# A change to a kernel

A Trainium2 kernel in raw Bass. Each change is traced through the code before it is run; then its result is given, and at the end why.

## The inputs

From the reference program:

~~~python
kernel_name = 'mk_seq_preln_d1_jaxref_r4_785af5'
~~~

The reference program's inputs, by name, type and shape:

~~~text
L0_attn_x: float32 [32, 512, 256]
L0_attn_Wq: float32 [256, 256]
L0_attn_Wk: float32 [256, 256]
L0_attn_Wv: float32 [256, 256]
L0_attn_Wu: float32 [256, 256]
L0_attn_bu: float32 [256]
L0_ffn_W_r: float32 [256, 256]
L0_ffn_W_k: float32 [256, 256]
L0_ffn_W_v: float32 [256, 256]
L0_ffn_mu_r: float32 [256]
L0_ffn_mu_k: float32 [256]
~~~

## The kernel

This version passes the check below. Parts that the changes do not touch are left out, as marked.

~~~python
from contextlib import ExitStack
import concourse.bass as bass
from concourse import mybir
ALU = mybir.AluOpType
ACT = mybir.ActivationFunctionType
AX = mybir.AxisListType
F32 = mybir.dt.float32
F32R = mybir.dt.float32r
BF16 = mybir.dt.bfloat16
P = 128
B, T, C = 32, 512, 256
H, D = 16, 16
HALF = D // 2
CB = C // P
TC = T // P
GH = 4
NG = H // GH
# ... lines 18 to 26 stand in the diff
FIRST, LAST = -3, B + 1
LOOP_FROM, LOOP_PAIRS = 2, 13
CONSTS = 7
LOOP_TO = LOOP_FROM + 2 * LOOP_PAIRS
class Seq:
    def __init__(self, add, i=None):
        self.add, self.i = add, i
    def plus(self, d):
        return Seq(self.add + d, self.i)
    def active(self):
        return self.i is not None or 0 <= self.add < B
    def index(self, eng):
        return self.add if self.i is None else eng.snap(self.i * 2 + self.add)
    def has(self, per, n):
        return self.i is not None or per * self.add + n > 0
    def count(self, per, n):
        if self.i is None:
            return min(max(per * self.add + n, 0), per * B)
# ... lines 45 to 51 stand in the diff
        def sem(name):
            return ctx.enter_context(nc.semaphore(name))
        ident = sb("ident", [P, P])
        WEIGHTS = ("q", "k", "v", "u", "r", "fk", "fv")
        w_hi = {n: sb("w_hi_" + n, [P, CB, C], F32R) for n in WEIGHTS}
        w_lo = {n: sb("w_lo_" + n, [P, CB, C], F32R) for n in WEIGHTS}
        cos_sb = sb("cos_sb", [P, T])
        sin_sb = sb("sin_sb", [P, T])
# ... lines 60 to 67 stand in the diff
        xnT_hi = sb("xnT_hi", [P, CB, T], F32R)
        xnT_lo = sb("xnT_lo", [P, CB, T], F32R)
        stats1 = sb("stats1", [P, TC, 6])
        mv1 = sb("mv1", [P, TC, 2])
        rs1 = sb("rs1", [P, TC])
        nm1 = sb("nm1", [P, TC])
# ... lines 74 to 84 stand in the diff
        y = [sb(f"y{n}", [P, TC, C]) for n in range(2)]
        yn = sb("yn", [P, TC, C])
        ynT = sb("ynT", [P, CB, T + 1])
        sums = ynT[:, 0, 1:T + 1]
        stats2 = sb("stats2", [P, TC, 6])
        mv2 = sb("mv2", [P, TC, 2])
        rs2 = sb("rs2", [P, TC])
        nm2 = sb("nm2", [P, TC])
        ve2 = sb("ve2", [P, TC])
        mean2 = sb("mean2", [P, TC])
        mixT = yn[:, :, :].rearrange("p (o c) d -> p o (c d)", o=CB)
        xrT = sb("xrT", [P, CB, T])
        r_hi = sb("r_hi", [P, CB, T], F32R)
        r_lo = sb("r_lo", [P, CB, T], F32R)
        f_hi = sb("f_hi", [P, CB, T], F32R)
        f_lo = sb("f_lo", [P, CB, T], F32R)
        gate = sb("gate", [P, TC, C])
        st_ps = ctx.enter_context(nc.psum_tensor("st_ps", [P, 2, T], F32))
        s_ps = ctx.enter_context(nc.psum_tensor("s_ps", [P, 2, T], F32))
        pv_ps = ctx.enter_context(nc.psum_tensor("pv_ps", [P, 2, T], F32))
        d_ps = ctx.enter_context(nc.psum_tensor("d_ps", [P, 2, T], F32))
        w_qk_in, w_in, c_in, ident_ok, const_ok = sem("w_qk_in"), sem("w_in"), sem("c_in"), sem("ident_ok"), sem("const_ok")
        wT_ready, w_hi_done, wT_done = sem("wT_ready"), sem("w_hi_done"), sem("wT_done")
        x_in, xres_in, parts_out, stack_in = sem("x_in"), sem("xres_in"), sem("parts_out"), sem("stack_in")
        mrow_in, attn_in, out_stored = sem("mrow_in"), sem("attn_in"), sem("out_stored")
        st_ready, s_ready, pv_done = sem("st_ready"), sem("s_ready"), sem("pv_done")
        xT_ready, qk_ready, v_ready = sem("xT_ready"), sem("qk_ready"), sem("v_ready")
# ... lines 112 to 118 stand in the diff
        f_hi_done, f_lo_done = sem("f_hi_done"), sem("f_lo_done")
        a_hi_done, a_lo_done = sem("a_hi_done"), sem("a_lo_done")
        relu_done, tanh_done = sem("relu_done"), sem("tanh_done")
        max_done, msplit = sem("max_done"), sem("msplit")
        ln1_stat, ln2_stat = sem("ln1_stat"), sem("ln2_stat")
        ln1_scale, ln2_scale = sem("ln1_scale"), sem("ln2_scale")
# ... lines 125 to 142 stand in the diff
        BANK = {job: k % 2 for job, k in NUMBER.items()}
        DENSE = ["O1", "V0", "V1", "XT", "WU0", "WU1", "Q0", "Q1", "YT", "K0", "K1", "FK0", "FK1", "R0", "R1", "O0"]
        MAX_T = {1: (0, 1), 5: (0, 2), 9: (0, 3), 13: (1, 0)}
        def bank_reader(b, n):
            while True:
                n -= 2
                if n < 0:
                    n += len(JOBS)
                    b = b.plus(-1)
                if b.i is None and b.add < FIRST:
                    return None
                _, d, _, done, per, k = JOBS[n]
                if b.plus(d).active():
                    return done, b.plus(d).count(per, k)
        def weight_bank(w):
            return (d_ps, st_ps, s_ps, pv_ps)[w // 2][:, w % 2, :]
        def steps(eng, body, first=FIRST):
            for b in range(first, LOOP_FROM):
                body(Seq(b), b % 2)
            with eng.Fori(0, LOOP_PAIRS) as i:
                for par in range(2):
                    body(Seq(LOOP_FROM + par, i), par)
            for b in range(LOOP_TO, LAST + 1):
# ... lines 166 to 174 stand in the diff
            sp.dma_start(xn[:, :, :], x[0].rearrange("(c p) d -> p c d", p=P)).then_inc(x_in, 16)
            for w, src in enumerate((wq, wk, wv, wu, w_r, w_k, w_v)):
                sp.dma_start(probs[:, w // GH, w % GH, :].rearrange("p (o c) -> p o c", o=CB),
                             src.rearrange("(o p) c -> p o c", p=P)).then_inc(w_qk_in if w < 2 else w_in, 16)
            sp.dma_start(cos_sb[:, :], cos_t).then_inc(c_in, 16)
            sp.dma_start(sin_sb[:, :], sin_t).then_inc(c_in, 16)
            sp.dma_start(bu_sb[:, :], bu.rearrange("(a c) -> a c", a=1).to_broadcast([P, C])).then_inc(c_in, 16)
            for n, mu in enumerate((mu_r, mu_k)):
                for o in range(CB):
                    sp.dma_start(mu_sb[:, n, o:o + 1],
                                 mu[o * P:(o + 1) * P].rearrange("(p a) -> p a", a=1)).then_inc(c_in, 16)
            def carry_wait(b):
                if b.i is not None:
                    sp.sem_inc(sp_passed, 1)
            def step(b, par):
                def store_out():
                    s = b.plus(-2)
                    if s.active():
                        n = s.index(sp)
                        sp.wait_ge(out_done, s.count(2, 2))
                        carry_wait(b)
                        sp.dma_start(out[n].rearrange("(c p) d -> p c d", p=P),
                                     gate[:, :, :]).then_inc(out_stored, 16)
                def load_stacks(go):
# ... lines 199 to 201 left out
                    if go == 0:
                        sp.wait_ge(parts_out, s.count(32, 32))
                        carry_wait(b)
# ... lines 205 to 218 stand in the diff
                    sp.wait_ge(attn_done, s.count(4, g + 1))
                    carry_wait(b)
                    if g == 0:
# ... lines 222 to 239 stand in the diff
                        if b.plus(-2).has(2, 2):
                            sp.wait_ge(out_done, b.plus(-2).count(2, 2))
                        carry_wait(b)
                        sp.dma_start(y[par][:, :, :], x[n].rearrange("(c p) d -> p c d", p=P)).then_inc(xres_in, 16)
                def load_x():
                    s = b.plus(3)
                    if s.active():
                        n = s.index(sp)
                        sp.wait_ge(xT_ready, b.plus(2).count(2, 2))
                        carry_wait(b)
                        sp.dma_start(xn[:, :, :], x[n].rearrange("(c p) d -> p c d", p=P)).then_inc(x_in, 16)
                def store_parts(s, half, t):
# ... lines 252 to 261 stand in the diff
                store_parts(b.plus(1), 1 - par, 1)
                load_stacks(0)
                load_x()
# ... lines 265 to 272 left out
                store_parts(b.plus(2), par, 0)
            steps(sp, step, FIRST + 1)
            sp.wait_ge(out_stored, 16 * B)
        @block.gpsimd
        def _(pool):
# ... lines 278 to 282 left out
            nc.gpsimd.memset(mhalf[:, :], -0.5).then_inc(const_ok, 1)
            pool.wait_ge(const_ok, 1)
            def step(b, par):
                def finish():
                    s = b.plus(-2)
                    if s.active():
                        for n in range(2):
                            pool.wait_ge(gated, s.count(2, n + 1))
                            t = gate[:, 2 * n:2 * n + 2, :]
                            nc.gpsimd.tensor_tensor(t, t, y[par][:, 2 * n:2 * n + 2, :], ALU.add).then_inc(out_done, 1)
                def add_bu():
                    s = b.plus(-1)
                    if s.active():
                        pool.wait_ge(xres_in, s.count(16, 16))
                        nc.gpsimd.tensor_tensor(y[1 - par][:, :, :], y[1 - par][:, :, :],
                                                bu_sb[:, :].rearrange("p (a c) -> p a c", a=1)
                                                .to_broadcast([P, TC, C]), ALU.add).then_inc(bu_added, 1)
                def rope_mults(t, r):
                    s = b.plus(2)
                    if s.active() and not first(s):
# ... lines 303 to 310 stand in the diff
                                                    ALU.mult).then_inc(rope_step, 1)
                        else:
                            pool.wait_ge(rope_step, s.count(12, k))
# ... lines 314 to 318 left out
                def rope_sums(t):
                    s = b.plus(2)
                    if s.active() and not first(s):
                        pool.wait_ge(rope_step, s.count(12, 6 * t + 3))
                        nc.gpsimd.tensor_tensor(rot[:, t, 1, :], rot[:, t, 1, :], rope_t[:, 0, :],
                                                ALU.add).then_inc(rope_step, 1)
# ... lines 325 to 340 stand in the diff
                    if s.active():
                        pool.wait_ge(ynT_done, s.count(2, o + 1))
                        if s.plus(-1).has(2, o + 1):
                            pool.wait_ge(r_lo_done, s.plus(-1).count(2, o + 1))
                        nc.gpsimd.tensor_tensor(xrT[:, o, :], ynT[:, o, 1:T + 1], ynT[:, o, 0:T],
                                                ALU.subtract).then_inc(diff_done, 1)
                def low_r(o):
                    s = b.plus(-1)
                    if s.active():
                        pool.wait_ge(r_hi_done, s.count(2, o + 1))
                        nc.gpsimd.tensor_tensor(r_lo[:, o, :], xrT[:, o, :], r_hi[:, o, :],
                                                ALU.subtract).then_inc(r_lo_done, 1)
                def low_a(o):
                    s = b.plus(-1)
                    if s.active():
                        pool.wait_ge(a_hi_done, s.count(2, o + 1))
                        nc.gpsimd.tensor_tensor(f_lo[:, o, :], attnT[:, o, :], f_hi[:, o, :],
                                                ALU.subtract).then_inc(a_lo_done, 1)
                def low_f(k, o):
                    s = b.plus(-1)
                    if s.active():
                        pool.wait_ge(f_hi_done, s.count(4, 2 * k + o + 1))
                        nc.gpsimd.tensor_tensor(f_lo[:, o, :], mixT[:, o, :], f_hi[:, o, :],
                                                ALU.subtract).then_inc(f_lo_done, 1)
# ... lines 365 to 374 left out
                        pool.wait_ge(relu_done, s.count(2, o + 1))
                        nc.gpsimd.tensor_tensor(mixT[:, o, :], mixT[:, o, :], mixT[:, o, :], ALU.mult).then_inc(ksq_done, 1)
# ... lines 377 to 383 stand in the diff
                rope_mults(0, 0)
                rope_mults(0, 1)
# ... lines 386 to 391 left out
                low_r(0)
                rope_mults(1, 1)
# ... lines 394 to 416 stand in the diff
        def _(act):
            def step(b, par):
                def v_evac(n):
                    s = b.plus(1)
                    if s.active():
                        act.wait_ge(v_ready, s.count(2, n + 1))
                        if b.plus(-1).has(UNITS, UNITS):
                            act.wait_ge(pv_done, b.plus(-1).count(UNITS, UNITS))
                        nc.scalar.activation(
                            v_ext[1 - par][:, 2 * n:2 * n + 2, 0:H * VW].rearrange("p c (h d) -> p c h d", h=H)[:, :, :, 0:D],
                            d_ps[:, BANK["V", n], :].rearrange("p (c h d) -> p c h d", c=2, h=H), ACT.Copy).then_inc(v_done, 1)
                def xT_evac(n):
                    s = b.plus(2)
                    if s.active():
                        act.wait_ge(xT_ready, s.count(2, n + 1))
                        if s.plus(-1).has(2, 2):
                            act.wait_ge(v_ready, s.plus(-1).count(2, 2))
                        nc.scalar.activation(xnT_hi[:, n, :], d_ps[:, BANK["XT", n], :], ACT.Copy).then_inc(xnT_done, 1)
                def yT_evac(n):
                    s = b.plus(-1)
                    if s.active():
                        act.wait_ge(yT_ready, s.count(2, n + 1))
                        if s.plus(-1).has(4, 4):
                            act.wait_ge(shift_done, s.plus(-1).count(4, 4))
                        if b.has(NG, 1):
                            act.wait_ge(attn_done, b.count(NG, 1))
                        nc.scalar.activation(ynT[:, n, 1:T + 1], d_ps[:, BANK["YT", n], :], ACT.Copy).then_inc(ynT_done, 1)
                def norm1(c):
# ... lines 445 to 449 left out
                def norm2(n):
                    s = b.plus(-1)
                    if s.active():
                        act.wait_ge(ln2_scale, s.count(4, 2 * n + 2))
                        if s.plus(-1).has(4, 4):
                            act.wait_ge(f_lo_done, s.plus(-1).count(4, 4))
                        for c in (2 * n, 2 * n + 1):
                            nc.scalar.activation(yn[:, c, :], y[1 - par][:, c, :], ACT.Identity, scale=rs2[:, c:c + 1],
                                                 bias=nm2[:, c:c + 1]).then_inc(yn_done, 1)
                def qk_evac(t, r):
                    s = b.plus(2)
                    if s.active():
                        act.wait_ge(qk_ready, s.count(4, 2 * t + r + 1))
                        if s.has(12, 6 * t):
                            act.wait_ge(rope_step, s.count(12, 6 * t))
                        nc.scalar.activation(rope_t[:, r, :], d_ps[:, BANK["QK"[t], r], :],
                                             ACT.Copy).then_inc(qk_done, 1)
                def high(t):
# ... lines 468 to 480 stand in the diff
                        act.wait_ge(k_ready, s.count(2, n + 1))
                        act.wait_ge(f_lo_done, s.count(4, n + 1))
                        nc.scalar.activation(mixT[:, n, :], d_ps[:, BANK["FK", n], :], ACT.Relu).then_inc(relu_done, 1)
                def high_r(o):
                    s = b.plus(-1)
                    if s.active():
                        act.wait_ge(shift_done, s.count(4, 3 + o))
                        if s.plus(-1).has(2, 2):
                            act.wait_ge(r_ready, s.plus(-1).count(2, 2))
                        nc.scalar.activation(r_hi[:, o, :], xrT[:, o, :], ACT.Copy).then_inc(r_hi_done, 1)
                def high_a(o):
                    s = b.plus(-1)
                    if s.active():
                        act.wait_ge(attn_in, s.count(64 * NG, 64 * 2 * (o + 1)))
                        if s.plus(-1).has(2, 2):
                            act.wait_ge(o_ready, s.plus(-1).count(2, 2))
                        nc.scalar.activation(f_hi[:, o, :], attnT[:, o, :], ACT.Copy).then_inc(a_hi_done, 1)
                def high_f(k, o):
# ... lines 499 to 507 left out
                    nc.scalar.activation(f_hi[:, o, :], mixT[:, o, :], ACT.Copy).then_inc(f_hi_done, 1)
                def tanh(n):
                    s = b.plus(-1)
                    if s.active():
                        act.wait_ge(r_ready, s.count(2, n + 1))
                        if s.has(16, 0):
# ... lines 514 to 520 stand in the diff
                          (6, 0): [(norm2, 0)], (6, 3): [(qk_evac, 0, 0)],
                          (7, 2): [(norm2, 1)], (7, 3): [(qk_evac, 0, 1)], (8, 2): [(yT_evac, 0)],
                          (8, 3): [(yT_evac, 1)], (9, 3): [(qk_evac, 1, 0)], (10, 0): [(high_f, 0, 0)],
                          (10, 1): [(high_f, 0, 1)], (11, 1): [(high, 0)], (10, 3): [(qk_evac, 1, 1)],
# ... lines 525 to 535 stand in the diff
                            n = GH * u + j
                            act.wait_ge(st_ready, b.count(SCORES, n + 1))
                            if j == 0:
                                if b.has(UNITS, u - SLOTS + 1):
                                    act.wait_ge(pv_done, b.count(UNITS, u - SLOTS + 1))
                            nc.scalar.activation(probs[:, u % SLOTS, j, :], st_ps[:, n % 2, :], ACT.Exp,
                                                 scale=float(D) ** -0.5).then_inc(exp_done, 1)
                        for f, *args in extras.get((u, j), []):
# ... lines 544 to 546 left out
        def _(dve):
            def turned_weight(w, name):
                dve.wait_ge(wT_ready, w + 1)
                src = weight_bank(w).rearrange("p (o i c) -> p o i c", o=CB, i=CB)
                scale = 0.5 if name == "fv" else 1.0
                def places(tile):
                    for o in range(CB):
                        for i in range(CB):
                            if name in ("q", "k"):
                                yield (src[:, o, i, :].rearrange("p (h i r) -> p r i h", i=HALF, r=2),
                                       tile[:, i, :].rearrange("p (r i h) -> p r i h", r=2, h=H)[:, :, :, o * 8:o * 8 + 8])
                            else:
                                yield src[:, o, i, :], tile[:, i, o * P:(o + 1) * P]
                for block, dst in places(w_hi[name]):
                    nc.vector.tensor_scalar(dst, block, scale, None, ALU.mult).then_inc(w_hi_done, 1)
                dve.wait_ge(w_hi_done, 4 * w + 4)
                for (block, dst), (_, high) in zip(places(w_lo[name]), places(w_hi[name])):
                    for r in range(2) if name in ("q", "k") else (slice(None),):
                        ins = nc.vector.scalar_tensor_tensor(out=dst[:, r], in0=block[:, r], scalar=scale,
                                                             in1=high[:, r], op0=ALU.mult, op1=ALU.subtract)
# ... lines 567 to 595 stand in the diff
                    blocks = sums.rearrange("p (k r) -> p k r", r=32)
                    if stage == 0:
                        dve.wait_ge(pv_done, s.count(UNITS, TC * (g + 1)))
                        if s.has(NG, g):
                            dve.wait_ge(attn_done, s.count(NG, g))
                        if g == 1 and s.plus(-1).has(4, 4):
                            dve.wait_ge(shift_done, s.plus(-1).count(4, 4))
                        nc.vector.transpose(sums, pv_ps[:, g % 2, :]).then_inc(norm_step, 1)
                    elif stage == 1:
                        dve.wait_ge(norm_step, s.count(3 * NG, 3 * g + 1))
                        nc.vector.reciprocal(inv[:, :], blocks[:, :, D]).then_inc(norm_step, 1)
                        dve.wait_ge(norm_step, s.count(3 * NG, 3 * g + 2))
                        nc.vector.tensor_tensor(blocks[:, :, 0:D], blocks[:, :, 0:D],
                                                inv[:, :].rearrange("p (k r) -> p k r", r=1)
                                                .to_broadcast([P, T // 32, D]), ALU.mult).then_inc(norm_step, 1)
                    else:
                        dve.wait_ge(norm_step, s.count(3 * NG, 3 * g + 3))
                        if s.has(64 * NG, 64 * g):
                            dve.wait_ge(attn_in, s.count(64 * NG, 64 * g))
                        nc.vector.transpose(attn[:, :], sums).then_inc(attn_done, 1)
                def residual(n):
# ... lines 617 to 623 left out
                    nc.vector.tensor_tensor(t, d_ps[:, BANK["WU", n], :], t, ALU.add).then_inc(res_done, 1)
# ... lines 625 to 648 left out
                def stats2_of(n, stage):
                    s = b.plus(-1)
                    if s.active():
                        if stage == 0:
                            dve.wait_ge(res_done, s.count(2, n + 1))
                        layer_stats(s, n, stage, ln2_stat, y[1 - par], stats2, mv2, ve2, mean2, yn_done)
                def split_xnT(n):
                    s = b.plus(2)
                    if s.active():
                        dve.wait_ge(xnT_done, s.count(2, n + 1))
                        nc.vector.tensor_tensor(xnT_lo[:, n, :], d_ps[:, BANK["XT", n], :], xnT_hi[:, n, :],
                                                ALU.subtract).then_inc(xnT_split, 1)
                def shift(n, o):
# ... lines 662 to 667 left out
                    dst = (xrT, mixT)[n]
                    nc.vector.scalar_tensor_tensor(out=dst[:, o, :], in0=xrT[:, o, :], in1=ynT[:, o, 0:T],
                                                   scalar=mu_sb[:, n, o:o + 1], op0=ALU.mult,
                                                   op1=ALU.add).then_inc(shift_done, 1)
                def gate_v(s, n):
                    if s.active():
                        dve.wait_ge(o_ready, s.count(2, n + 1))
                        dve.wait_ge(tanh_done, s.count(2, n + 1))
                        t = gate[:, 2 * n:2 * n + 2, :].rearrange("p c d -> p (c d)")
                        nc.vector.scalar_tensor_tensor(out=t, in0=t, scalar=1.0, in1=d_ps[:, BANK["O", n], :],
                                                       op0=ALU.add, op1=ALU.mult).then_inc(gated, 1)
                def first_rope(t):
                    if not first(b.plus(2)):
                        return
                    k = 6 * t
                    dve.wait_ge(qk_done, 2 * t + 1)
                    nc.vector.tensor_tensor(rot[:, t, 1, :], rope_t[:, 0, :], sin_sb[:, :], ALU.mult).then_inc(rope_step, 1)
                    nc.vector.tensor_tensor(rot[:, t, 0, :], rope_t[:, 0, :], cos_sb[:, :], ALU.mult).then_inc(rope_step, 1)
                    dve.wait_ge(rope_step, k + 2)
                    dve.wait_ge(qk_done, 2 * t + 2)
                    nc.vector.tensor_tensor(rope_t[:, 0, :], rope_t[:, 1, :], cos_sb[:, :], ALU.mult).then_inc(rope_step, 1)
                    dve.wait_ge(rope_step, k + 3)
                    nc.vector.tensor_tensor(rope_t[:, 1, :], rope_t[:, 1, :], sin_sb[:, :], ALU.mult).then_inc(rope_step, 1)
                    nc.vector.tensor_tensor(rot[:, t, 1, :], rot[:, t, 1, :], rope_t[:, 0, :], ALU.add).then_inc(rope_step, 1)
# ... lines 692 to 708 stand in the diff
                          (1, 3): [(normalise, prev, 3, 2)],
                          (2, 1): [(split_max, b, 1, 0)], (2, 2): [(split_max, b, 1, 1)],
# ... lines 711 to 722 left out
                          (13, 3): [(stats1_of, 1, 0)], (14, 0): [(stats1_of, 1, 1)],
                          (14, 1): [(split_max, nxt, 0, 0)], (14, 2): [(split_max, nxt, 0, 1)],
# ... lines 725 to 733 stand in the diff
                        for f, *args in extras.get((u, qc), []):
                            f(*args)
# ... lines 736 to 744 left out
        def _(pe):
            pe.wait_ge(ident_ok, 2)
            pe.wait_ge(w_qk_in, 16 * 2)
            for w in range(7):
                if w == 2:
                    pe.wait_ge(w_in, 16 * 5)
                src = probs[:, w // GH, w % GH, :].rearrange("p (o c) -> p o c", o=CB)
                for o in range(CB):
                    for i in range(CB):
                        ins = nc.tensor.transpose(weight_bank(w)[:, (o * CB + i) * P:(o * CB + i + 1) * P],
                                                  src[:, o, i * P:(i + 1) * P], ident[:, :])
                ins.then_inc(wT_ready, 1)
            pe.wait_ge(wT_done, 2)
            def step(b, par):
                def score_T(u, j):
# ... lines 760 to 785 stand in the diff
                    g, c = divmod(u, TC)
                    pe.wait_ge(exp_done, s.count(SCORES, GH * (u + 1)))
                    if u == 0:
                        pe.wait_ge(v_done, s.count(2, 2))
# ... lines 790 to 796 stand in the diff
                def open_bank(name, n):
                    free = bank_reader(b, NUMBER[name, n])
# ... lines 799 to 801 left out
                def row_max_T(s, g):
                    if not s.active():
                        return
                    pe.wait_ge(max_done, s.count(SCORES, GH * TC * (g + 1)))
                    w = GH * TC
                    bank = open_bank("M", g)
                    nc.tensor.transpose(bank[0:w, 0:P], mx[:, g * w:(g + 1) * w], ident[:, :]).then_inc(mt_ready, 1)
                def turn(s, name, n, src, src_done, done):
# ... lines 810 to 813 left out
                    for c in range(TC):
                        ins = nc.tensor.transpose(bank[:, c * P:(c + 1) * P], src[:, c, n * P:(n + 1) * P], ident[:, :])
                    ins.then_inc(done, 1)
                def products(bank, w, x, first, last):
                    for k, (a, z) in enumerate(((0, 0), (0, 1), (1, 0))):
                        ins = nc.tensor.matmul(bank, w[a], x[z], start=first and k == 0, stop=last and k == 2)
# ... lines 820 to 845 left out
                def dense(u, half):
# ... lines 847 to 855 left out
                    elif name[:-1] == "FK":
                        channel_rows(prev, "FK", int(name[-1]), half, weight("fk"), (f_hi, f_lo), f_lo_done, 4, 2, k_ready)
                    elif name[:-1] == "V":
                        token_rows(b.plus(1), "V", int(name[-1]), half, weight("v"), (xnT_hi, xnT_lo),
                                   xnT_split, 2, 2, v_ready)
                    elif name[:-1] == "WU":
                        token_rows(prev, "WU", int(name[-1]), half, weight("u"), (f_hi, f_lo), a_lo_done, 2, 2, wu_ready)
                    elif name[:-1] == "R":
                        token_rows(prev, "R", int(name[-1]), half, weight("r"), (r_hi, r_lo), r_lo_done, 2, 2, r_ready)
                    elif name[:-1] == "O":
                        token_rows(b.plus(-2) if name == "O1" else prev, "O", int(name[-1]), half, weight("fv"), (f_hi, f_lo), f_lo_done, 4, 4, o_ready)
                for u in range(UNITS):
                    for j in range(GH):
                        score_T(u, j)
                        score(u, j)
                        if j in (1, 2):
                            dense(u, j - 1)
                    if u == 0:
                        values(b.plus(-1), 1 - par, UNITS - 1)
                    else:
                        values(b, par, u - 1)
                    if u in MAX_T:
                        d, g = MAX_T[u]
                        row_max_T(b.plus(d), g)
# ... lines 880 to 886 stand in the diff
def kernel(**inputs):
    import numpy as np
    import concourse.bacc as bacc
    from concourse.bass_utils import run_bass_kernel_spmd
    half = C // 2
    theta = (np.float32(1.0) / np.float32(10000.0) ** (np.arange(half, dtype=np.float32) / np.float32(half))).astype(np.float32)
    angle = np.arange(T, dtype=np.float32)[None, :] * theta[:, None]
    order = np.arange(half).reshape(H, HALF).T.reshape(-1)
# ... lines 895 to 897 left out
    for name, a in [(n, inputs[n]) for n in _INS] + list(tables.items()):
        a = np.ascontiguousarray(a)
        arrays[f"in_{name}_dram"] = a
        args.append(nc.dram_tensor(f"in_{name}_dram", a.shape, mybir.dt.from_np(a.dtype), kind="ExternalInput").ap())
    args.append(nc.dram_tensor("out_0_dram", (B, T, C), F32, kind="ExternalOutput").ap())
# ... lines 903 to 905 left out
~~~

## The check

Each version is built for the chip and then run in the instruction-level simulator with its race detector on. The run must end, and the outputs must be finite and agree with the reference within bounds. A version can fail by a data race, a semaphore race, a deadlock, NaN or inf, wrong values, a read of memory that it has not written, or a refusal by the build. The simulator fills memory that was never written with NaN and refuses most reads of bytes that still belong to an earlier tile.

## Change 1, to the kernel above

~~~diff
--- before.py
+++ after.py
@@ -18,9 +18,10 @@
 UNITS = NG * TC
 SCORES = UNITS * GH
 LEAD = 7
-COPIES = 6
+COPIES = 3
 SROWS = COPIES * D
-MROWS = 3
+MROWS = 2
+PAIRS = H // 2
 VW = D + 1
 SLOTS = 2
 EPS = 1e-5
@@ -45,7 +46,7 @@
         assert per * self.add + n > 0
         return self.i * (2 * per) + (per * self.add + n)
 def layer_kernel(nc, x, wq, wk, wv, wu, bu, w_r, w_k, w_v, mu_r, mu_k, cos_t, sin_t, out):
-    scratch = nc.dram_tensor("parts_scratch", [2, 2, 3 * D, H * T], BF16)
+    scratch = nc.dram_tensor("parts_scratch", [2, 2, 2 * D, H * T], F32)
     with ExitStack() as ctx:
         def sb(name, shape, dt=F32):
             return ctx.enter_context(nc.sbuf_tensor(name, shape, dt))
@@ -60,8 +61,8 @@
         bu_sb = sb("bu_sb", [P, C])
         mhalf = sb("mhalf", [P, 2])
         mu_sb = sb("mu_sb", [P, 2, CB])
-        q_st = [sb(f"q_st{n}", [P, H, T], BF16) for n in range(2)]
-        k_st = [sb(f"k_st{n}", [P, H, T], BF16) for n in range(2)]
+        q_st = [sb(f"q_st{n}", [P, PAIRS, T], F32R) for n in range(2)]
+        k_st = [sb(f"k_st{n}", [P, PAIRS, T], F32R) for n in range(2)]
         v_ext = [sb(f"v_ext{n}", [P, TC, H * VW + 32 - VW]) for n in range(2)]
         probs = sb("probs", [P, SLOTS, GH, T])
         xn = sb("xn", [P, TC, C])
@@ -74,11 +75,10 @@
         ve1 = sb("ve1", [P, TC])
         mean1 = sb("mean1", [P, TC])
         rope_t = sb("rope_t", [P, 2, T])
-        rot = sb("rot", [P, 2, 2, T])
-        parts = sb("parts", [P, 2, 3, 2, T], BF16)
+        parts = sb("parts", [P, 2, 2, 2, T], F32R)
+        rot = parts[:, :, 1, :, :].bitcast(F32)
         mx = sb("mx", [P, H * TC])
-        mres = sb("mres", [GH * TC, P])
-        mparts = sb("mparts", [GH * TC, MROWS, P], BF16)
+        mparts = sb("mparts", [GH * TC, MROWS, P], F32R)
         inv = sb("inv", [P, T // 32])
         attn = sb("attn", [P, T])
         attnT = sb("attnT", [P, CB, T])
@@ -112,7 +112,7 @@
         mt_ready, wu_ready, yT_ready = sem("mt_ready"), sem("wu_ready"), sem("yT_ready")
         k_ready, r_ready, o_ready = sem("k_ready"), sem("r_ready"), sem("o_ready")
         exp_done, xn_done, xnT_done = sem("exp_done"), sem("xn_done"), sem("xnT_done")
-        v_done, hi_done, lo_done = sem("v_done"), sem("hi_done"), sem("lo_done")
+        v_done, hi_done = sem("v_done"), sem("hi_done")
         yn_done, ynT_done = sem("yn_done"), sem("ynT_done")
         xnT_split = sem("xnT_split")
         r_hi_done, r_lo_done = sem("r_hi_done"), sem("r_lo_done")
@@ -125,18 +125,18 @@
         norm_step, attn_done = sem("norm_step"), sem("attn_done")
         res_done, gated = sem("res_done"), sem("gated")
         qk_done, rope_step = sem("qk_done"), sem("rope_step")
-        sub1, sub2 = sem("sub1"), sem("sub2")
+        sub2 = sem("sub2")
         bu_added, diff_done, shift_done = sem("bu_added"), sem("diff_done"), sem("shift_done")
         ksq_done, out_done = sem("ksq_done"), sem("out_done")
         dve_passed, sp_passed = sem("dve_passed"), sem("sp_passed")
-        JOBS = [("O", -2, 1, gated, 2, 2), ("V", 1, 0, v_done, 2, 1), ("M", 0, 1, msplit, 16, 6),
+        JOBS = [("O", -2, 1, gated, 2, 2), ("V", 1, 0, v_done, 2, 1), ("M", 0, 1, msplit, 8, 4),
                 ("V", 1, 1, v_done, 2, 2), ("XT", 2, 0, xnT_split, 2, 1), ("XT", 2, 1, xnT_split, 2, 2),
-                ("WU", -1, 0, res_done, 2, 1), ("WU", -1, 1, res_done, 2, 2), ("M", 0, 2, msplit, 16, 10),
+                ("WU", -1, 0, res_done, 2, 1), ("WU", -1, 1, res_done, 2, 2), ("M", 0, 2, msplit, 8, 6),
                 ("Q", 2, 0, qk_done, 4, 1), ("Q", 2, 1, qk_done, 4, 2),
                 ("YT", -1, 0, ynT_done, 2, 1), ("YT", -1, 1, ynT_done, 2, 2),
-                ("K", 2, 0, qk_done, 4, 3), ("M", 0, 3, msplit, 16, 14), ("K", 2, 1, qk_done, 4, 4),
+                ("K", 2, 0, qk_done, 4, 3), ("M", 0, 3, msplit, 8, 8), ("K", 2, 1, qk_done, 4, 4),
                 ("FK", -1, 0, relu_done, 2, 1), ("FK", -1, 1, relu_done, 2, 2),
-                ("R", -1, 0, tanh_done, 2, 1), ("M", 1, 0, msplit, 16, 2), ("R", -1, 1, tanh_done, 2, 2),
+                ("R", -1, 0, tanh_done, 2, 1), ("M", 1, 0, msplit, 8, 2), ("R", -1, 1, tanh_done, 2, 2),
                 ("O", -1, 0, gated, 2, 1)]
         assert len(JOBS) % 2 == 0
         NUMBER = {(name, n): k for k, (name, _, n, *_) in enumerate(JOBS)}
@@ -166,9 +166,15 @@
                 body(Seq(b), b % 2)
         def first(s):
             return s.i is None and s.add == 0
-        def row_max_at(b, u):
-            h = u + LEAD
-            return (b, h) if h < H else (b.plus(1), h - H)
+        def head_at(p):
+            slot = p // 2
+            return 8 * (slot // 4) + 4 * (p % 2) + slot % 4
+        def row_max_at(b, u, j):
+            n = GH * (u + LEAD) + j
+            return (b, n) if n < SCORES else (b.plus(1), n - SCORES)
+        def max_place(n):
+            pair, half, qc = n // 8, 1 - n % 2, n % 8 // 2
+            return half, pair, qc
         block = ctx.enter_context(nc.Block())
         @block.sync
         def _(sp):
@@ -205,14 +211,19 @@
                         if b.plus(-1).has(SCORES, SCORES):
                             sp.wait_ge(st_ready, b.plus(-1).count(SCORES, SCORES))
                     n = 1 - par
-                    q_src, k_src = scratch[n, 0], scratch[n, 1]
-                    for part, copies, row in ((0, 3, 0),) if go == 0 else ((1, 2, 3 * D), (2, 1, 5 * D)):
-                        rows = q_src[part * D:(part + 1) * D, :]
-                        rep = bass.AP(rows.tensor, rows.offset, [[0, copies]] + [list(a) for a in rows.ap])
-                        sp.dma_start(q_st[n][row:row + copies * D, :, :].rearrange("p h t -> p (h t)"),
-                                     rep).then_inc(stack_in, 16)
-                        sp.dma_start(k_st[n][row:row + copies * D, :, :].rearrange("p h t -> p (h t)"),
-                                     k_src[0:copies * D, :]).then_inc(stack_in, 16)
+                    for half in range(2):
+                        row = 64 * half
+                        src_q, src_k = (scratch[n, t].rearrange("r (a e c) -> r a e c", a=2, e=2)[:, :, half, :] for t in range(2))
+                        high_q = src_q[0:D]
+                        twice = bass.AP(high_q.tensor, high_q.offset, [[0, 2]] + [list(a) for a in high_q.ap])
+                        if go == 0:
+                            pieces = ((q_st[n], row, 2 * D, twice), (k_st[n], row, 2 * D, src_k[0:2 * D]))
+                        else:
+                            pieces = ((q_st[n], row + 2 * D, D, src_q[D:2 * D]),
+                                      (k_st[n], row + 2 * D, D, src_k[0:D]))
+                        for dst, at, count, src in pieces:
+                            sp.dma_start(dst[at:at + count, :, :].bitcast(F32).rearrange("p (a h) t -> p a (h t)", a=2),
+                                         src).then_inc(stack_in, 16)
                 def move_attn(s, g):
                     if not s.active():
                         return
@@ -222,18 +233,20 @@
                         if s.plus(-1).has(2, 2):
                             sp.wait_ge(wu_ready, s.plus(-1).count(2, 2))
                     for j in range(GH):
-                        row = (g * GH + j) * D
+                        row = head_at(g * GH + j) * D
                         sp.dma_start(attnT[row % P:row % P + D, row // P, :],
                                      attn[32 * j:32 * j + D, :]).then_inc(attn_in, 16)
                 def move_max(s, g):
                     if not s.active():
                         return
-                    sp.wait_ge(msplit, s.count(16, 4 * g + 4))
+                    sp.wait_ge(msplit, s.count(8, 2 * g + 2))
                     dst = q_st[(s.add) % 2]
-                    for m in range(MROWS):
-                        sp.dma_start(dst[SROWS + m:SROWS + m + 1, g * GH:(g + 1) * GH, :]
-                                     .rearrange("p h (c t) -> p (h c) t", c=TC),
-                                     mparts[:, m, :]).then_inc(mrow_in, 16)
+                    for half in range(2):
+                        for m in range(MROWS):
+                            row = 64 * half + SROWS + m
+                            sp.dma_start(dst[row:row + 1, 2 * g:2 * g + 2, :].bitcast(F32)
+                                         .rearrange("p h (c t) -> p (h c) t", c=TC),
+                                         mparts[half * 2 * TC:(half + 1) * 2 * TC, m, :].bitcast(F32)).then_inc(mrow_in, 16)
                 def load_residual():
                     if b.active():
                         n = b.index(sp)
@@ -252,10 +265,10 @@
                     if s.active():
                         sp.wait_ge(sub2, s.count(2, t + 1))
                         carry_wait(b)
-                        if s.plus(-2).has(96, 96):
-                            sp.wait_ge(stack_in, s.plus(-2).count(96, 96))
-                        sp.dma_start(scratch[half, t].rearrange("(k r i) (h c) -> (i h) (k r) c", k=3, r=2, h=H),
-                                     parts[:, t, :, :, :].rearrange("p k r c -> p (k r) c")).then_inc(parts_out, 16)
+                        if s.plus(-2).has(128, 128):
+                            sp.wait_ge(stack_in, s.plus(-2).count(128, 128))
+                        sp.dma_start(scratch[half, t].rearrange("(k r i) (h c) -> (i h) (k r) c", k=2, r=2, h=H),
+                                     parts[:, t, :, :, :].bitcast(F32).rearrange("p k r c -> p (k r) c")).then_inc(parts_out, 16)
                 move_attn(b.plus(-1), 3)
                 move_max(b, 1)
                 store_out()
@@ -303,8 +316,8 @@
                         k = 6 * t + 2 * r
                         pool.wait_ge(qk_done, s.count(4, 2 * t + r + 1))
                         if r == 0:
-                            if s.plus(-1).has(2, t + 1):
-                                pool.wait_ge(sub2, s.plus(-1).count(2, t + 1))
+                            if s.plus(-1).has(32, 32):
+                                pool.wait_ge(parts_out, s.plus(-1).count(32, 32))
                             nc.gpsimd.tensor_tensor(rot[:, t, 1, :], rope_t[:, 0, :], sin_sb[:, :],
                                                     ALU.mult).then_inc(rope_step, 1)
                             nc.gpsimd.tensor_tensor(rot[:, t, 0, :], rope_t[:, 0, :], cos_sb[:, :],
@@ -325,16 +338,11 @@
                         pool.wait_ge(rope_step, s.count(12, 6 * t + 4))
                         nc.gpsimd.tensor_tensor(rot[:, t, 0, :], rot[:, t, 0, :], rope_t[:, 1, :],
                                                 ALU.subtract).then_inc(rope_step, 1)
-                def rest1(t):
+                def low_parts(t):
                     s = b.plus(2)
                     if s.active() and not first(s):
                         pool.wait_ge(hi_done, s.count(2, t + 1))
-                        nc.gpsimd.tensor_tensor(rot[:, t, :, :], rot[:, t, :, :], parts[:, t, 0, :, :],
-                                                ALU.subtract).then_inc(sub1, 1)
-                def rest2(s, t):
-                    if s.active() and not first(s):
-                        pool.wait_ge(lo_done, s.count(2, t + 1))
-                        nc.gpsimd.tensor_tensor(parts[:, t, 2, :, :], rot[:, t, :, :], parts[:, t, 1, :, :],
+                        nc.gpsimd.tensor_tensor(parts[:, t, 1, :, :], rot[:, t, :, :], parts[:, t, 0, :, :],
                                                 ALU.subtract).then_inc(sub2, 1)
                 def difference(o):
                     s = b.plus(-1)
@@ -377,7 +385,6 @@
                 finish()
                 add_bu()
                 low_a(0)
-                rest2(b.plus(1), 1)
                 low_a(1)
                 for n in range(2):
                     scales(b.plus(-1), n, ln2_stat, ln2_scale, ve2, mean2, rs2, nm2)
@@ -394,23 +401,23 @@
                 square(0)
                 low_r(1)
                 scales(b.plus(3), 0, ln1_stat, ln1_scale, ve1, mean1, rs1, nm1)
-                rest1(0)
+                low_parts(0)
                 square(1)
                 low_f(1, 0)
                 low_f(1, 1)
                 scales(b.plus(3), 1, ln1_stat, ln1_scale, ve1, mean1, rs1, nm1)
                 rope_sums(1)
-                rest2(b.plus(2), 0)
-                rest1(1)
+                low_parts(1)
             step(Seq(FIRST), FIRST % 2)
             for n in range(2):
-                pool.wait_ge(const_ok, 2 * n + 1)
+                pool.wait_ge(const_ok, 3 * n + 1)
                 nc.gpsimd.memset(v_ext[n][:, :, :], 1.0).then_inc(const_ok, 1)
-                pool.wait_ge(const_ok, 2 * n + 2)
-                nc.gpsimd.memset(k_st[n][SROWS:SROWS + MROWS, :, :], 1.0).then_inc(const_ok, 1)
-            pool.wait_ge(const_ok, 5)
+                for half in range(2):
+                    pool.wait_ge(const_ok, 3 * n + 2 + half)
+                    nc.gpsimd.memset(k_st[n][64 * half + 32:64 * half + 64, :, :].bitcast(F32), 1.0).then_inc(const_ok, 1)
+            pool.wait_ge(const_ok, 7)
             nc.gpsimd.memset(ynT[:, :, 0:1], 0.0).then_inc(const_ok, 1)
-            pool.wait_ge(const_ok, 6)
+            pool.wait_ge(const_ok, 8)
             pool.wait_ge(c_in, 16 * CONSTS)
             steps(pool, step, FIRST + 1)
         @block.scalar
@@ -468,13 +475,7 @@
                     s = b.plus(2)
                     if s.active():
                         act.wait_ge(rope_step, s.count(12, 6 * t + 6))
-                        if s.plus(-1).has(32, 32):
-                            act.wait_ge(parts_out, s.plus(-1).count(32, 32))
                         nc.scalar.activation(parts[:, t, 0, :, :], rot[:, t, :, :], ACT.Copy).then_inc(hi_done, 1)
-                def middle(s, t):
-                    if s.active():
-                        act.wait_ge(sub1, s.count(2, t + 1))
-                        nc.scalar.activation(parts[:, t, 1, :, :], rot[:, t, :, :], ACT.Copy).then_inc(lo_done, 1)
                 def relu(n):
                     s = b.plus(-1)
                     if s.active():
@@ -514,7 +515,7 @@
                             act.wait_ge(out_stored, s.count(16, 0))
                         nc.scalar.activation(gate[:, 2 * n:2 * n + 2, :].rearrange("p c d -> p (c d)"),
                                              d_ps[:, BANK["R", n], :], ACT.Tanh, scale=0.5).then_inc(tanh_done, 1)
-                extras = {(0, 0): [(norm1, 0)], (0, 2): [(norm1, 1)], (1, 0): [(middle, b.plus(1), 1)],
+                extras = {(0, 0): [(norm1, 0)], (0, 2): [(norm1, 1)],
                           (1, 2): [(high_a, 0)], (1, 3): [(v_evac, 0)],
                           (2, 0): [(norm1, 2)], (2, 1): [(norm1, 3)], (2, 3): [(v_evac, 1)],
                           (3, 1): [(high_a, 1)], (3, 2): [(xT_evac, 0)], (3, 3): [(xT_evac, 1)],
@@ -525,11 +526,7 @@
                           (11, 0): [(high_r, 0)], (11, 3): [(relu, 0)], (12, 0): [(high_r, 1)],
                           (12, 3): [(relu, 1)], (13, 1): [(high_f, 1, 0)], (13, 3): [(tanh, 0)],
                           (14, 0): [(high_f, 1, 1)], (14, 3): [(tanh, 1)],
-                          (15, 0): [(middle, b.plus(2), 0)], (15, 2): [(high, 1)]}
-                if first(b.plus(2)):
-                    extras[15, 3] = [(middle, b.plus(2), 1)]
-                elif first(b.plus(1)):
-                    del extras[1, 0]
+                          (15, 2): [(high, 1)]}
                 for u in range(UNITS):
                     for j in range(GH):
                         if b.active():
@@ -567,29 +564,25 @@
                 ins.then_inc(wT_done, 1)
             def step(b, par):
                 def row_max(u, qc):
-                    s, h = row_max_at(b, u)
-                    if s.active():
-                        n = h * TC + qc
+                    s, n = row_max_at(b, u, qc)
+                    if s.active():
+                        half, pair, chunk = max_place(n)
+                        col = GH * TC * (pair // 2) + 2 * TC * half + TC * (pair % 2) + chunk
                         dve.wait_ge(s_ready, s.count(SCORES, n + 1))
-                        nc.vector.tensor_reduce(mx[:, n:n + 1], s_ps[:, n % 2, :], AX.X, ALU.max).then_inc(max_done, 1)
+                        nc.vector.tensor_reduce(mx[:, col:col + 1], s_ps[:, n % 2, :], AX.X, ALU.max).then_inc(max_done, 1)
                 def split_max(s, g, half):
                     if not s.active():
                         return
                     m = d_ps[0:GH * TC, BANK["M", g], 0:P]
                     if half == 0:
                         dve.wait_ge(mt_ready, s.count(4, g + 1))
-                        if s.has(48 * NG, 48 * g):
-                            dve.wait_ge(mrow_in, s.count(48 * NG, 48 * g))
+                        if s.has(64 * NG, 64 * g):
+                            dve.wait_ge(mrow_in, s.count(64 * NG, 64 * g))
                         nc.vector.tensor_scalar(mparts[:, 0, :], m, -1.0, None, ALU.mult).then_inc(msplit, 1)
-                        dve.wait_ge(msplit, s.count(16, 4 * g + 1))
-                        nc.vector.scalar_tensor_tensor(out=mres[:, :], in0=m, scalar=-1.0, in1=mparts[:, 0, :],
+                    else:
+                        dve.wait_ge(msplit, s.count(8, 2 * g + 1))
+                        nc.vector.scalar_tensor_tensor(out=mparts[:, 1, :], in0=m, scalar=-1.0, in1=mparts[:, 0, :],
                                                        op0=ALU.mult, op1=ALU.subtract).then_inc(msplit, 1)
-                    else:
-                        dve.wait_ge(msplit, s.count(16, 4 * g + 2))
-                        nc.vector.tensor_copy(mparts[:, 1, :], mres[:, :]).then_inc(msplit, 1)
-                        dve.wait_ge(msplit, s.count(16, 4 * g + 3))
-                        nc.vector.tensor_tensor(mparts[:, 2, :], mres[:, :], mparts[:, 1, :],
-                                                ALU.subtract).then_inc(msplit, 1)
                 def normalise(s, g, stage):
                     if not s.active():
                         return
@@ -692,17 +685,12 @@
                     dve.wait_ge(rope_step, k + 4)
                     nc.vector.tensor_tensor(rot[:, t, 0, :], rot[:, t, 0, :], rope_t[:, 1, :],
                                             ALU.subtract).then_inc(rope_step, 1)
-                def first_rest(t, part):
+                def first_low(t):
                     if not first(b.plus(2)):
                         return
-                    if part == 0:
-                        dve.wait_ge(hi_done, t + 1)
-                        nc.vector.tensor_tensor(rot[:, t, :, :], rot[:, t, :, :], parts[:, t, 0, :, :],
-                                                ALU.subtract).then_inc(sub1, 1)
-                    else:
-                        dve.wait_ge(lo_done, t + 1)
-                        nc.vector.tensor_tensor(parts[:, t, 2, :, :], rot[:, t, :, :], parts[:, t, 1, :, :],
-                                                ALU.subtract).then_inc(sub2, 1)
+                    dve.wait_ge(hi_done, t + 1)
+                    nc.vector.tensor_tensor(parts[:, t, 1, :, :], rot[:, t, :, :], parts[:, t, 0, :, :],
+                                            ALU.subtract).then_inc(sub2, 1)
                 prev, nxt = b.plus(-1), b.plus(1)
                 extras = {(0, 0): [(gate_v, b.plus(-2), 0)], (0, 3): [(gate_v, b.plus(-2), 1)],
                           (1, 0): [(normalise, prev, 3, 0)], (1, 1): [(normalise, prev, 3, 1)],
@@ -725,9 +713,9 @@
                           (15, 0): [(normalise, b, 2, 0)], (15, 1): [(normalise, b, 2, 1)],
                           (15, 3): [(normalise, b, 2, 2)]}
                 if first(b.plus(2)):
-                    extras[5, 0] = [(first_rope, 0), (first_rope, 1), (first_rest, 0, 0)]
+                    extras[5, 0] = [(first_rope, 0), (first_rope, 1), (first_low, 0)]
                     extras[7, 3] = extras.pop((8, 3)) + extras.pop((9, 1)) + extras.pop((13, 3)) + extras.pop((14, 0))
-                    extras[8, 0] = [(first_rest, 0, 1), (first_rest, 1, 0), (first_rest, 1, 1)]
+                    extras[8, 0] = [(first_low, 1)]
                 for u in range(UNITS):
                     for qc in range(TC):
                         row_max(u, qc)
@@ -760,26 +748,29 @@
                     if not b.active():
                         return
                     g, c = divmod(u, TC)
-                    n, h = GH * u + j, GH * g + j
+                    n, p = GH * u + j, GH * g + j
+                    row, slot = 64 * (p % 2), p // 2
                     if c == 0 and j == 0:
-                        pe.wait_ge(mrow_in, b.count(48 * NG, 48 * (g + 1)))
+                        pe.wait_ge(mrow_in, b.count(64 * NG, 64 * (g + 1)))
                     if b.has(SCORES, n - 1):
                         pe.wait_ge(exp_done, b.count(SCORES, n - 1))
-                    nc.tensor.matmul(st_ps[:, n % 2, :], k_st[par][0:SROWS + MROWS, h, c * P:(c + 1) * P],
-                                     q_st[par][0:SROWS + MROWS, h, :], start=True, stop=True).then_inc(st_ready, 1)
-                def score(u, qc):
-                    s, h = row_max_at(b, u)
-                    if not s.active():
-                        return
-                    n, half = h * TC + qc, s.add % 2
+                    nc.tensor.matmul(st_ps[:, n % 2, :],
+                                     k_st[par][row:row + SROWS + MROWS, slot, c * P:(c + 1) * P],
+                                     q_st[par][row:row + SROWS + MROWS, slot, :], start=True, stop=True).then_inc(st_ready, 1)
+                def score(u, j):
+                    s, n = row_max_at(b, u, j)
+                    if not s.active():
+                        return
+                    half, slot, qc = max_place(n)
+                    row, at = 64 * half, s.add % 2
                     if n == 0:
-                        pe.wait_ge(stack_in, s.count(96, 96))
+                        pe.wait_ge(stack_in, s.count(128, 128))
                         if first(s):
                             pe.wait_ge(wT_done, 7)
                     if s.has(SCORES, n - 1):
                         pe.wait_ge(max_done, s.count(SCORES, n - 1))
-                    nc.tensor.matmul(s_ps[:, n % 2, :], q_st[half][0:SROWS, h, qc * P:(qc + 1) * P],
-                                     k_st[half][0:SROWS, h, :], start=True, stop=True).then_inc(s_ready, 1)
+                    nc.tensor.matmul(s_ps[:, n % 2, :], q_st[at][row:row + SROWS, slot, qc * P:(qc + 1) * P],
+                                     k_st[at][row:row + SROWS, slot, :], start=True, stop=True).then_inc(s_ready, 1)
                 def values(s, half, u):
                     if not s.active():
                         return
@@ -790,7 +781,7 @@
                     if c == 0 and s.has(3 * NG, 3 * g - 5):
                         pe.wait_ge(norm_step, s.count(3 * NG, 3 * g - 5))
                     for j in range(GH):
-                        h = GH * g + j
+                        h = head_at(GH * g + j)
                         ins = nc.tensor.matmul(pv_ps[32 * j:32 * j + 32, g % 2, :], v_ext[half][:, c, VW * h:VW * h + 32],
                                                probs[:, u % SLOTS, j, :], start=(c == 0), stop=(c == TC - 1))
                     ins.then_inc(pv_done, 1)
@@ -880,7 +871,7 @@
             for b in range(FIRST, -1):
                 step(Seq(b), b % 2)
             pe.wait_ge(wT_done, 4)
-            pe.wait_ge(const_ok, 6)
+            pe.wait_ge(const_ok, 8)
             steps(pe, step, -1)
 _INS = ["L0_attn_x", "L0_attn_Wq", "L0_attn_Wk", "L0_attn_Wv", "L0_attn_Wu", "L0_attn_bu",
         "L0_ffn_W_r", "L0_ffn_W_k", "L0_ffn_W_v", "L0_ffn_mu_r", "L0_ffn_mu_k"]
~~~

### Trace

1. Hunks in order.
 - Constants: `COPIES=3` gives SROWS=48; `MROWS=2`; PAIRS=8.
 - scratch becomes F32 with 2*D rows.
 - q_st and k_st become `[P, 8, T]` F32R.
 - parts becomes `[P,2,2,2,T]` F32R, with `rot` an F32 view of part 1. mres is gone and mparts is F32R.
 - lo_done and sub1 are removed. The M entries of JOBS use 8 msplit increments.
 - New `head_at` and `max_place`, and a changed `row_max_at`.
 - SP: load_stacks, move_attn, move_max and store_parts (128 per sequence of stack_in, 64 per group of mrow_in).
 - Pool: rope WAR wait, low_parts, k_st memsets, const_ok up to 8.
 - ACT: `middle` and the parts_out wait in `high` are removed.
 - DVE: row_max columns, split_max, first_low.
 - PE: score_T, score, values, const_ok 8.

2. Space. q_st was 16\*512\*2 = 16 KiB per partition each; now 8\*512\*4 = 16 KiB. parts plus rot was 12+8 KiB; now it is 16 KiB. The total shrinks.

3. Operand rows. q rows at a half are high, high (`twice`), then low (`src_q[D:2*D]`). k rows are high, low (`src_k[0:2*D]`), then high. The products are hh + hl + lh, 48 rows. Rows 48 and 49 hold the split negated maximum in q and ones in k, so K=50. The row starts are 0 and 64, both legal row tile starts. Only low·low is dropped, which is small.

4. Head order. The scratch view `(a e c)` puts head 8a+4e+hh at half e, slot 4a+hh. `head_at(p)` gives 8\*(slot//4)+4\*(p%2)+slot%4, the same. Group 0 has heads 0,4,1,5; group 1 has 2,6,3,7; group 2 has 8,12,9,13. Groups 0 and 1 fill attnT block 0, which matches high_a's `64 * 2 * (o + 1)`. `values` uses `head_at` for v_ext; the last head reads columns 255 to 286 of 287.

5. Maxima. For n, pair=n//8, half=1-n%2, chunk=n%8//2. The column is 16\*(pair//2)+8\*half+4\*(pair%2)+chunk, a bijection inside a block of 16. Group g is n=16g..16g+15, and row_max_T waits for max_done 16(g+1). After the transpose, mparts rows 8\*half..8\*half+7 are ordered slot, chunk. move_max writes them as `(h c) t` into slots 2g and 2g+1: 8\*128 elements on both sides. MAX_T at u=1,5,9,13 has n past 32, 48, 64 and 16 by then, so the data exist.

6. Counts. msplit: two per group, 8 per sequence; JOBS carries 4, 6, 8 and, for the next sequence, 2, which agree with 2g+2. mrow_in: 2 halves \* 2 parts \* 16 = 64 per group. stack_in: 4 DMAs per call, two calls, 128. const_ok: mhalf 1; n=0 gives 2, 3, 4 under waits 1, 2, 3; n=1 gives 5, 6, 7 under waits 4, 5, 6; ynT gives 8 after 7. PE waits for 8. All agree.

7. Does split_max still protect mparts? Stage 0 waits for mrow_in 64\*g before writing part 0, and part 1 follows on the same queue after a wait on msplit. The Trainium skill warns that a DVE read after a DVE write needs a semaphore; `dve.wait_ge(msplit, s.count(8, 2 * g + 1))` supplies it. The PSUM bank is reused only after count 2g+2.

8. The rot alias. Could Pool overwrite part 1 while the store DMA of the previous sequence reads it? `pool.wait_ge(parts_out, s.plus(-1).count(32, 32))` stands in r == 0 for each t before the write. For sequence 1 the value is 32. ACT's `high` lost its own parts_out wait, but waits for rope_step 6t+6, incremented by Pool after that wait, so the order carries over. Sequence 0 has no earlier store. low_parts writes over rot only after hi_done, so ACT has read it; the in-place subtract reads and writes the same elements. Closed.

9. Does the earlier Pool wait close a cycle? In step b, SP stores sequence b+1, t=1, after move_attn (DVE at (1,3)), move_max(b,1) (DVE at (2,2)) and store_out (Pool `finish`, earlier in its step). The sub2 it needs comes from low_parts(1) at the end of Pool's step b-1. None of these needs Pool past rope_mults(0,0). No cycle.

10. First sequence. At b=-2 DVE's (5,0) waits for qk_done and hi_done 1, and (8,0) waits for hi_done 2. The old code waited at the same places for the same and for lo_done too, so the wait set is a subset. ACT's high(0) at (11,1) and high(1) at (15,2) have rope_step from DVE. No `middle` reference remains in extras, and nothing waits on sub1 or lo_done.

11. The memset overlap. `k_st[n][64 * half + 32:64 * half + 64` covers rows 32..47, which load_stacks(1) also fills. Can the memset come after the DMA? Sequence 0 is loaded at b=-1. Go 0 writes rows 0..31 and 64..95, disjoint from the memset. SP then runs load_x at b=-1, which waits for xT_ready of sequence 1, count 4. PE produces that in step -1, after `pe.wait_ge(const_ok, 8)`. load_stacks(1) is not printed; load_x directly follows load_stacks(0), so the go 1 call can only sit in the omitted lines 265-272, after load_x. The memset is therefore ordered first. Buffer 1 is loaded later still. The start partitions 32 and 96 span 32 rows each.

12. Tile reuse of q_st/k_st. Go 0 waits for st_ready of b-1 in full; matmuls complete in order by the Trainium skill's TensorE page, so the score reads are finished too. Scratch reuse waits for stack_in 128 of s-2.

13. PSUM and row tiles. The Trainium skill's PSUM page warns that two row tiles must not write one bank at once. st_ps: row 64\*(j%2), bank n%2 = j%2, so each bank belongs to one row tile. s_ps: half=1-n%2, bank n%2, again one tile per bank. Other matmuls use pv_ps and d_ps. No collision.

14. DMA shapes. `twice` has pattern (2,16,2,2048) against a destination of (32,2,2048); element counts are both 131072. The source has four dimensions that do not merge, where the old `rep` had three. If the builder bounds the dimensions of a plain DMA, it would refuse here; the Trainium skill does not state such a bound. The count of descriptors is small. Bitcasts to F32 avoid a cast, which SP's queue may not do. The repeat is on the source only, which is permitted.

15. Precision and dtype. ACT and Pool write F32R parts, DVE writes F32R mparts, and the DMAs carry the bytes unchanged. PE reads F32R for both operands. High plus low keeps nearly the precision of fp32.

16. Weighing. No count, order or index fault is found. The riskiest new access is the memset over k_st rows 32..47, closed by `pe.wait_ge(const_ok, 8)` through load_x's xT_ready wait. The residual doubt is the four-dimensional source of `twice`, a possible build refusal. The forecast is a pass.

Verdict before the run: it passes the check (chance of passing: 68 in 100).

### Result

The version passed the check.

## Why change 1 passed

A near version failed with a data race:

~~~text
RaceCondition: Single-core race (core 0)
READ(attnT) without proper synchronization with prior op WRITE(attnT) that updates attn_in to 144, but this READ only waited on attn_in >= 128. The prior op is SDMA packets on HWDGE queue of SP (qSPDynamicHW) engines 0,1,2,3,4,5,6,7,8,9,10,11,12,13,14,15 (#67 on engine 0).
Prior Instruction I-136 :  SP DMACopy wait:S[attn_done]>=3 out=[dt.float32@attnT_set+65536:[[1024, 16], [1, 512]]] in=[dt.float32@attn_set:[[512, 16], [1, 512]]] queue=qSPDynamicHW mode=Copy oob_is_err=True cce_op=AluOpType.bypass single_packet=False ant_dge_precooked=False  update:S[attn_in]+=16
[cut]
~~~

From that version to this one:

~~~diff
--- before.py
+++ after.py
@@ -168,5 +168,6 @@
             return s.i is None and s.add == 0
         def head_at(p):
-            return p // 2 + PAIRS * (p % 2)
+            slot = p // 2
+            return 8 * (slot // 4) + 4 * (p % 2) + slot % 4
         def row_max_at(b, u, j):
             n = GH * (u + LEAD) + j
@@ -212,14 +213,15 @@
                     n = 1 - par
                     for half in range(2):
-                        row, cols = 64 * half, slice(half * PAIRS * T, (half + 1) * PAIRS * T)
-                        high_q = scratch[n, 0][0:D, cols]
+                        row = 64 * half
+                        src_q, src_k = (scratch[n, t].rearrange("r (a e c) -> r a e c", a=2, e=2)[:, :, half, :] for t in range(2))
+                        high_q = src_q[0:D]
                         twice = bass.AP(high_q.tensor, high_q.offset, [[0, 2]] + [list(a) for a in high_q.ap])
                         if go == 0:
-                            pieces = ((q_st[n], row, 2 * D, twice), (k_st[n], row, 2 * D, scratch[n, 1][0:2 * D, cols]))
+                            pieces = ((q_st[n], row, 2 * D, twice), (k_st[n], row, 2 * D, src_k[0:2 * D]))
                         else:
-                            pieces = ((q_st[n], row + 2 * D, D, scratch[n, 0][D:2 * D, cols]),
-                                      (k_st[n], row + 2 * D, D, scratch[n, 1][0:D, cols]))
+                            pieces = ((q_st[n], row + 2 * D, D, src_q[D:2 * D]),
+                                      (k_st[n], row + 2 * D, D, src_k[0:D]))
                         for dst, at, count, src in pieces:
-                            sp.dma_start(dst[at:at + count, :, :].bitcast(F32).rearrange("p h t -> p (h t)"),
+                            sp.dma_start(dst[at:at + count, :, :].bitcast(F32).rearrange("p (a h) t -> p a (h t)", a=2),
                                          src).then_inc(stack_in, 16)
                 def move_attn(s, g):
~~~

The easiest thing to break is the order in which heads reach `attnT`. `high_a(o)` reads block o once `attn_in` reaches `64 * 2 * (o + 1)` in a sequence, that is, for block 0, after two of the four groups. That threshold is right only if the first two groups fill all of block 0.

In this version `return 8 * (slot // 4) + 4 * (p % 2) + slot % 4` gives group 0 heads 0, 4, 1, 5 and group 1 heads 2, 6, 3, 7. These are exactly the heads 0 to 7 of block 0. The scratch view `"r (a e c) -> r a e c"` puts head 8a+4e+h in half e, slot 4a+h, so the stacks and `head_at` agree.

The near version had `p // 2 + PAIRS * (p % 2)`. Its group 0 took heads 0, 8, 1, 9, and head 4 came first in group 2. The message shows that write: it waits for `attn_done` >= 3, starts at offset 65536 = 64 rows of 1024, and raises `attn_in` to 128 + 16 = 144. The reader waited only for 128; it is likely `high_a(0)`, which the message does not name.

The rule comes from the code's count and from the message: a read must be ordered after every write it covers; here the wait of `high_a` on `attn_in` must count the increment of every DMA that writes its block.

On a chip. No chip run of this version is shown, and a pass in the simulator leaves that open.

The trace in hindsight. Step 4 decided it: it lists the heads of groups 0, 1 and 2 and ties groups 0 and 1 to the threshold in `high_a`. Step 16 ranks the memset as riskiest instead, though the near version's run shows that the head order was the fragile place.

Step 13 is false in "Other matmuls use pv_ps and d_ps": the weight transposes also write `st_ps` for w = 2, 3 and `s_ps` for w = 4, 5, through `weight_bank`. They are done before any score, which waits for `wT_done` 7.

Step 11 rests on left-out lines for the place of `load_stacks(1)`. Step 14 is false in "four dimensions that do not merge": a row of scratch is 8192 elements and the `a` step is 4096 with a count of 2, so the row and `a` dimensions of `twice` merge into one of step 4096 and count 32, which leaves three. The pass shows that the build takes `twice`, but not that it would take a source whose four dimensions cannot merge.

To carry over. When a change permutes which heads a group handles, list the destination block of every group's writes and check that each reader's unchanged semaphore threshold still covers the last write into its block. Check too that the load layout follows the same permutation.
